# Start-up and per-image schedule rework: whole-K first matmuls, PE warm-up matmuls, first-image tap matrices in group pairs, and re-timed statistics and tap chain on all engines

A Trainium2 kernel in raw Bass, reviewed for correctness before it was run.

## The reference

~~~python
import numpy as np
import jax
import jax.numpy as jnp
def _softmax(x, axis=-1):
    return jax.nn.softmax(x, axis=axis)
def _gelu(x):
    return jax.nn.gelu(x, approximate=True)
def _silu(x):
    return jax.nn.silu(x)
def _sigmoid(x):
    return jax.nn.sigmoid(x)
def _layernorm(x, axis=-1, eps=1e-05):
    m = jnp.mean(x, axis=axis, keepdims=True)
    v = jnp.var(x, axis=axis, keepdims=True)
    return (x - m) / jnp.sqrt(v + eps)
def _scatter_add(tgt, idx, src, axis=0):
    return tgt.at[idx].add(src)
def _segment_sum(src, seg, n):
    return jax.ops.segment_sum(src, seg, n)
kernel_name = 'mk_conv_preact_d1_conv_nchw64_r2_b7154a'
def setup_inputs(seed: int=0):
    np.random.seed(seed)
    _w = jnp.asarray
    def _rec_inputs():
        import jax
        import jax.numpy as jnp
        _gk = jax.random.key(seed)
        x = -7.109e-05 + 0.9999 * jax.random.normal(jax.random.fold_in(_gk, 1), (16, 32, 128, 128), jnp.float32)
        return x
    x = _rec_inputs()
    def _L0_conv_setup():
        import jax, jax.numpy as jnp
        from jax import lax
        import numpy as np
        B, C, H, W = (16, 32, 128, 128)
        K = 3
        PAD = (K - 1) // 2
        key = jax.random.key(seed)
        ks = jax.random.split(key, 5)
        x = jax.random.normal(ks[0], (B, C, H, W), dtype=jnp.float32)
        w1 = jax.random.normal(ks[1], (C * K * K, C), dtype=jnp.float32) * 0.1
        b1 = jax.random.normal(ks[2], (C * K * K,), dtype=jnp.float32) * 0.1
        fscale = jax.random.normal(ks[3], (C,), dtype=jnp.float32) * 0.1
        conv_bias = jax.random.normal(ks[4], (C,), dtype=jnp.float32) * 0.1
        return {'x': x, 'w1': w1, 'b1': b1, 'fscale': fscale, 'conv_bias': conv_bias}
    _L0_conv_all = _L0_conv_setup()
    _L0_conv_in = {k: v for k, v in _L0_conv_all.items() if k in ('w1', 'b1', 'fscale', 'conv_bias')}
    del _L0_conv_all
    return {'x': x, 'L0_conv_w1': _L0_conv_in['w1'], 'L0_conv_b1': _L0_conv_in['b1'], 'L0_conv_fscale': _L0_conv_in['fscale'], 'L0_conv_conv_bias': _L0_conv_in['conv_bias']}
def reference(x, L0_conv_w1, L0_conv_b1, L0_conv_fscale, L0_conv_conv_bias):
    import jax
    import jax.numpy as jnp
    def _L0_conv_ref(x, w1, b1, fscale, conv_bias):
        import jax, jax.numpy as jnp
        from jax import lax
        import numpy as np
        B, C, H, W = (16, 32, 128, 128)
        K = 3
        PAD = (K - 1) // 2
        b, c, h, w = x.shape
        avg = x.mean(axis=(2, 3))
        dyn = avg @ w1.T + b1
        wk = jax.nn.sigmoid(dyn).reshape(b * c, 1, K, K)
        xf = x.reshape(1, b * c, h, w)
        y = lax.conv_general_dilated(xf, wk, window_strides=(1, 1), padding=[(PAD, PAD), (PAD, PAD)], feature_group_count=b * c, dimension_numbers=('NCHW', 'OIHW', 'NCHW'))
        y = y.reshape(b, c, h, w) + conv_bias[None, :, None, None]
        fs = fscale[None, :, None, None]
        return (x - y) * fs * x + y
    def _gn(v, G=32, eps=1e-05):
        B_, C_, H_, W_ = v.shape
        g = v.reshape(B_, G, C_ // G, H_, W_)
        m = jnp.mean(g, axis=(2, 3, 4), keepdims=True)
        s = jnp.var(g, axis=(2, 3, 4), keepdims=True)
        return ((g - m) / jnp.sqrt(s + eps)).reshape(v.shape)
    def _ln_c(v, eps=1e-06):
        m = jnp.mean(v, axis=1, keepdims=True)
        s = jnp.var(v, axis=1, keepdims=True)
        return (v - m) / jnp.sqrt(s + eps)
    def _ln_t(v, eps=1e-05):
        m = jnp.mean(v, axis=-1, keepdims=True)
        s = jnp.var(v, axis=-1, keepdims=True)
        return (v - m) / jnp.sqrt(s + eps)
    def _to_tokens(v):
        B_, C_, H_, W_ = v.shape
        return v.reshape(B_, C_, H_ * W_).transpose(0, 2, 1)
    def _from_tokens(t, like):
        B_, C_, H_, W_ = like.shape
        return t.transpose(0, 2, 1).reshape(B_, C_, H_, W_)
    x = x + _L0_conv_ref(_gn(x), L0_conv_w1, L0_conv_b1, L0_conv_fscale, L0_conv_conv_bias)
    return x
_drawn_inputs = setup_inputs
def setup_inputs(seed=0):
    import zlib
    import numpy as np
    out = dict(_drawn_inputs(seed))
    spreads = {}
    factors = {}
    for name, (base, spread) in spreads.items():
        noise = np.random.default_rng([zlib.crc32(name.encode()), seed]).standard_normal(out[name].shape)
        drawn = base * np.exp(spread * noise) if base else spread * noise
        out[name] = jnp.asarray(drawn.astype(out[name].dtype))
    for name, factor in factors.items():
        out[name] = (out[name] * factor).astype(out[name].dtype)
    return out
~~~

## The kernel before

This version passed the check below.

~~~python
from contextlib import ExitStack
import numpy as np
import concourse.bass as bass
from concourse import mybir
F32 = mybir.dt.float32
ALU = mybir.AluOpType
ACT = mybir.ActivationFunctionType
AX_X = mybir.AxisListType.X
B, C, H, W = 16, 32, 128, 128
TAPS = 3
PARITIES, ROWS, SLOTS = 2, 16, 4
HALF = ROWS * SLOTS
PARTS = PARITIES * HALF
GROUPS = C // SLOTS
STEP = ROWS - 2
BLOCKS = (H - 2) // STEP
COLS = W // PARITIES
STRIDE = COLS + 2
SPAN = BLOCKS * COLS
BANK = 512
BANKS = 2
CUT = 5
START = BANK - CUT * COLS
LAID = BLOCKS * STRIDE
CONV_TILES = 3
LAG = 1
START_AHEAD, AHEAD = 4, 6
PIECES = ((0, 1), (1, BLOCKS))
IMAGE = H * W
EPS = 1e-5
TINY = 1e-18
SETS = TAPS * TAPS
KEPT = TAPS + 1
MATRICES = GROUPS * KEPT + 1
TRIPLES = HALF // TAPS
XBUFS, OBUFS = 5, 2
LOADS = 2
STORES = 2
FIRST_LOADS = 4
PAIR = 2
PAIRS = GROUPS // PAIR
INPUTS = TAPS * C + TAPS
_AT = {}
_N = 0
for _name, _width in (("average", PARTS), ("band", HALF), ("centre", GROUPS * SETS),
                      ("spread", INPUTS), ("phase", PARTS), ("own", SLOTS), ("counts", 1)):
    _AT[_name] = (_N, _N + _width)
    _N += _width
CONST_COLS = _N
def place():
    p = np.arange(PARTS)
    return p // HALF, p % HALF // SLOTS, p % SLOTS
def phases():
    _, row, slot = place()
    return (row + slot) % TAPS
def constants():
    parity, row, slot = place()
    phase = phases()
    own = slot[:, None] == np.arange(SLOTS)[None, :]
    same = slot[:, None] == slot[None, :]
    c = np.zeros((PARTS, CONST_COLS), np.float32)
    def put(name, value):
        a, b = _AT[name]
        c[:value.shape[0], a:b] = value.reshape(value.shape[0], -1)
    new = np.where(row < ROWS - STEP, COLS, SPAN).astype(np.float32) / np.float32(IMAGE)
    put("average", same * new[:, None])
    put("counts", (row >= ROWS - STEP).astype(np.float32))
    m = np.arange(HALF)
    band = ((slot[:, None] == m % SLOTS) & (np.abs(row[:, None] - m // SLOTS) <= 1)).astype(np.float32)
    put("band", band)
    centre = np.zeros((PARTS, GROUPS, TAPS, TAPS), np.float32)
    for p in range(PARTS):
        centre[p, :, 1, phase[p]] = -1.0
    put("centre", centre)
    spread = np.zeros((PARTS, INPUTS), np.float32)
    for ph in range(TAPS):
        giver = (parity == 0) & (row == ph)
        spread[:, ph * C:(ph + 1) * C] = np.repeat(own & giver[:, None], GROUPS, axis=1)
        spread[:, TAPS * C + ph] = giver & (slot == 0)
    put("spread", spread)
    put("phase", row[:, None] == phase[None, :])
    put("own", own.astype(np.float32))
    return c
def lay_out_weights(w1, b1, fscale, conv_bias):
    _, _, slot = place()
    w = w1.reshape(SLOTS, GROUPS, TAPS, TAPS, SLOTS, GROUPS)
    b = b1.reshape(SLOTS, GROUPS, TAPS, TAPS)
    wr = np.zeros((TAPS, SLOTS, GROUPS, GROUPS, TAPS, TAPS, SLOTS), np.float32)
    br = np.zeros((TAPS, GROUPS, TAPS, TAPS, SLOTS), np.float32)
    for ph in range(TAPS):
        for q in range(TAPS):
            kh = (ph - q + 1) % TAPS
            for k in range(TAPS):
                wr[ph, :, :, :, k, q, :] = w[:, :, kh, TAPS - 1 - k].transpose(2, 3, 1, 0)
                br[ph, :, k, q, :] = b[:, :, kh, TAPS - 1 - k].transpose(1, 0)
    wr = np.concatenate([wr.reshape(TAPS * C, -1), br.reshape(TAPS, -1)])
    gate = np.stack([fscale.reshape(SLOTS, GROUPS)[slot], conv_bias.reshape(SLOTS, GROUPS)[slot]], axis=1)
    return wr, np.ascontiguousarray(gate.reshape(PARTS, -1))
def lay_out_image(x):
    v = x.reshape(B, SLOTS, GROUPS, H, COLS, PARITIES)
    laid = np.zeros((B, PARITIES, ROWS, SLOTS, GROUPS, BLOCKS, STRIDE), np.float32)
    for k in range(BLOCKS):
        rows = v[:, :, :, STEP * k:STEP * k + ROWS]
        laid[:, :, :, :, :, k, 1:1 + COLS] = rows.transpose(0, 5, 3, 1, 2, 4)
    return laid.reshape(B, PARTS, GROUPS * LAID)
def gather_image(laid):
    v = np.asarray(laid).reshape(B, PARITIES, ROWS, SLOTS, GROUPS, BLOCKS, COLS)
    out = np.empty((B, SLOTS, GROUPS, H, COLS, PARITIES), np.float32)
    for k in range(BLOCKS):
        first = 0 if k == 0 else 1
        last = ROWS if k == BLOCKS - 1 else ROWS - 1
        out[:, :, :, STEP * k + first:STEP * k + last] = v[:, :, first:last, :, :, k].transpose(0, 3, 4, 2, 5, 1)
    return out.reshape(B, C, H, W)
def build(nc, x, w1r, gate, const, out):
    with ExitStack() as ctx:
        def sb(name, shape, dt=F32):
            return ctx.enter_context(nc.sbuf_tensor(name, shape, dt))
        def ps(name, shape):
            return ctx.enter_context(nc.psum_tensor(name, shape, F32))
        def sem(name):
            return ctx.enter_context(nc.semaphore(name))
        cst = sb("cst", [PARTS, CONST_COLS])
        w1s = sb("w1s", [INPUTS, GROUPS * SETS * SLOTS])
        gates = sb("gates", [PARTS, 2, GROUPS])
        ones = sb("ones", [PARTS, GROUPS * 2])
        minus_half = sb("minus_half", [PARTS, GROUPS])
        eps = sb("eps", [PARTS, GROUPS])
        above = sb("above", [PARTS, GROUPS])
        below = sb("below", [PARTS, GROUPS])
        usable = sb("usable", [PARTS, GROUPS])
        stand_in = sb("stand_in", [PARTS, GROUPS])
        neg_fs = sb("neg_fs", [PARTS, GROUPS])
        neg_f = sb("neg_f", [PARTS, GROUPS])
        inv_neg_f = sb("inv_neg_f", [PARTS, GROUPS])
        warm = sb("warm", [PARTS, 1])
        def const_of(name):
            a, b = _AT[name]
            return cst[:, a:b]
        xs = sb("xs", [PARTS, XBUFS, GROUPS, BLOCKS, STRIDE])
        taps = sb("taps", [PARTS, 2, MATRICES * HALF])
        outs = sb("outs", [PARTS, OBUFS, GROUPS, SPAN])
        linear = sb("linear", [PARTS, GROUPS, SPAN])
        pieces = sb("pieces", [PARTS, 2, GROUPS, len(PIECES), 6])
        row_stats = sb("row_stats", [PARTS, 2, GROUPS, 2])
        neg_mean = sb("neg_mean", [PARTS, 2, GROUPS])
        moments = sb("moments", [PARTS, 2, GROUPS])
        square = sb("square", [PARTS, GROUPS])
        zstats = sb("zstats", [PARTS, 2, GROUPS])
        numbers = sb("numbers", [PARTS, 2, 3, GROUPS])
        VAR, G1, R = range(3)
        roots = sb("roots", [PARTS, 2, GROUPS])
        beta = sb("beta", [PARTS, 2, GROUPS])
        bias_part = sb("bias_part", [PARTS, GROUPS])
        one_more = sb("one_more", [PARTS, GROUPS])
        gain = sb("gain", [PARTS, 2, GROUPS])
        offset = sb("offset", [PARTS, 2, GROUPS])
        avg = sb("avg", [PARTS, GROUPS])
        avg_cols = sb("avg_cols", [PARTS, INPUTS])
        avg_rows = sb("avg_rows", [INPUTS, PARTS])
        own_dyn = sb("own_dyn", [PARTS, GROUPS * SETS, SLOTS])
        dyn = sb("dyn", [PARTS, GROUPS * SETS])
        sig = sb("sig", [PARTS, GROUPS * SETS])
        less_one = sb("less_one", [PARTS, GROUPS * SETS])
        tap = sb("tap", [PARTS, GROUPS, SETS])
        conv_ps = ps("conv_ps", [128, CONV_TILES, BANKS * BANK])
        stat_ps = ps("stat_ps", [128, 512])
        dyn_ps = ps("dyn_ps", [128, 512])
        band_ps = dyn_ps[:, 320:320 + HALF]
        mean_ps = stat_ps[:, 0:GROUPS]
        zstats_ps = stat_ps[:, GROUPS:3 * GROUPS]
        avg_ps = stat_ps[0:INPUTS, 128:128 + PARTS]
        first_loaded = [sem(f"first_loaded{k}") for k in range(FIRST_LOADS)]
        x_loaded = [[sem(f"x_loaded{b}_{h}") for h in range(LOADS)] for b in range(XBUFS)]
        outs_free = [sem(f"outs_free{b}") for b in range(OBUFS)]
        params_loaded = sem("params_loaded")
        consts_loaded = sem("consts_loaded")
        ones_set = sem("ones_set")
        edges_zeroed = sem("edges_zeroed")
        table_loaded = sem("table_loaded")
        sides_ready = sem("sides_ready")
        usable_ready = sem("usable_ready")
        parts_ready = sem("parts_ready")
        neg_f_ready = sem("neg_f_ready")
        inv_ready = sem("inv_ready")
        last_columns_set = sem("last_columns_set")
        pieces_done = sem("pieces_done")
        counted_ready = sem("counted_ready")
        rows_done = sem("rows_done")
        mean_half = sem("mean_half")
        mean_done = sem("mean_done")
        neg_mean_ready = sem("neg_mean_ready")
        dev_ready = sem("dev_ready")
        square_ready = sem("square_ready")
        moments_ready = sem("moments_ready")
        zstats_half = sem("zstats_half")
        zstats_done = sem("zstats_done")
        zstats_copied = sem("zstats_copied")
        var_ready = sem("var_ready")
        r_ready = sem("r_ready")
        g1_ready = sem("g1_ready")
        roots_ready = sem("roots_ready")
        beta_ready = sem("beta_ready")
        bias_ready = sem("bias_ready")
        constants_set = sem("constants_set")
        centred_ready = sem("centred_ready")
        avg_ready = sem("avg_ready")
        avg_cols_ready = sem("avg_cols_ready")
        avg_rows_done = sem("avg_rows_done")
        avg_rows_ready = sem("avg_rows_ready")
        dyn_half = sem("dyn_half")
        dyn_done = sem("dyn_done")
        own_dyn_ready = sem("own_dyn_ready")
        dyn_ready = sem("dyn_ready")
        sig_ready = sem("sig_ready")
        less_one_ready = sem("less_one_ready")
        tap_ready = sem("tap_ready")
        gain_ready = sem("gain_ready")
        matrices_ready = sem("matrices_ready")
        even_done = sem("even_done")
        conv_done = sem("conv_done")
        product_ready = sem("product_ready")
        linear_ready = sem("linear_ready")
        out_ready = sem("out_ready")
        last_ready = sem("last_ready")
        block = ctx.enter_context(nc.Block())
        def at_least(eng, s, value):
            if value > 0:
                eng.wait_ge(s, value)
        def wait_for_x(eng, i, g):
            if i == 0:
                per = GROUPS // FIRST_LOADS
                eng.wait_ge(first_loaded[g // per], 16)
            else:
                eng.wait_ge(x_loaded[i % XBUFS][g // (GROUPS // LOADS)], 16 * (i // XBUFS + (i % XBUFS > 0)))
        @block.sync
        def _(sp):
            def load(i):
                per = GROUPS // LOADS
                for h in range(LOADS):
                    if i >= XBUFS:
                        sp.wait_ge(product_ready, GROUPS * (i - XBUFS) + per * (h + 1))
                        sp.wait_ge(linear_ready, GROUPS * (i - XBUFS) + per * (h + 1))
                    sp.dma_start(xs[:, i % XBUFS, per * h:per * (h + 1)].rearrange("p g k w -> p (g k w)"),
                                 x[i][:, per * h * LAID:per * (h + 1) * LAID]).then_inc(x_loaded[i % XBUFS][h], 16)
            def load_first():
                per = GROUPS // FIRST_LOADS
                for k in range(FIRST_LOADS):
                    sp.dma_start(xs[:, 0, per * k:per * (k + 1)].rearrange("p g k w -> p (g k w)"),
                                 x[0][:, per * k * LAID:per * (k + 1) * LAID]).then_inc(first_loaded[k], 16)
            def store(i, first, count):
                sp.dma_start(out[i][:, first * SPAN:(first + count) * SPAN],
                             outs[:, i % OBUFS, first:first + count].rearrange("p g n -> p (g n)")
                             ).then_inc(outs_free[i % OBUFS], 16)
            load_first()
            sp.dma_start(cst[:], const).then_inc(consts_loaded, 16)
            sp.dma_start(w1s[:], w1r).then_inc(params_loaded, 16)
            sp.dma_start(gates[:].rearrange("p a g -> p (a g)"), gate).then_inc(params_loaded, 16)
            for i in range(1, XBUFS):
                load(i)
            for i in range(B - 1):
                per = PAIRS // STORES
                for h in range(STORES):
                    sp.wait_ge(out_ready, PAIRS * i + per * (h + 1))
                    store(i, h * per * PAIR, per * PAIR)
                if i + XBUFS < B:
                    load(i + XBUFS)
            for k in range(PAIRS - 1):
                sp.wait_ge(out_ready, PAIRS * (B - 1) + k + 1)
                store(B - 1, k * PAIR, PAIR)
            for k in range(PAIR):
                sp.wait_ge(last_ready, k + 1)
                store(B - 1, (PAIRS - 1) * PAIR + k, 1)
            sp.wait_ge(outs_free[0], 16 * STORES * (B // 2))
            sp.wait_ge(outs_free[1], 16 * STORES * (B // 2 - 1) + 16 * (PAIRS - 1 + PAIR))
        @block.tensor
        def _(pe):
            pe.wait_ge(consts_loaded, 16)
            def mean_even(j):
                pe.wait_ge(rows_done, j + 1)
                nc.tensor.matmul(mean_ps, const_of("average")[0:HALF], row_stats[0:HALF, j % 2, :, 0],
                                 start=True, stop=False).then_inc(mean_half, 1)
            def mean_odd(j):
                pe.wait_ge(mean_half, j + 1)
                nc.tensor.matmul(mean_ps, const_of("average")[HALF:], row_stats[HALF:, j % 2, :, 0],
                                 start=False, stop=True).then_inc(mean_done, 1)
            def spread_even(j):
                pe.wait_ge(moments_ready, j + 1)
                nc.tensor.matmul(zstats_ps, const_of("average")[0:HALF], moments[0:HALF].rearrange("p a g -> p (a g)"),
                                 start=True, stop=False).then_inc(zstats_half, 1)
            def spread_odd(j):
                pe.wait_ge(zstats_half, j + 1)
                nc.tensor.matmul(zstats_ps, const_of("average")[HALF:], moments[HALF:].rearrange("p a g -> p (a g)"),
                                 start=False, stop=True).then_inc(zstats_done, 1)
            def averages(j):
                pe.wait_ge(avg_cols_ready, j + 1)
                nc.tensor.matmul(avg_ps, avg_cols[0:HALF], const_of("phase")[0:HALF],
                                 start=True, stop=True).then_inc(avg_rows_done, 1)
            def dynamics_first(j):
                pe.wait_ge(constants_set, 1)
                at_least(pe, matrices_ready, 2 * j)
                pe.wait_ge(avg_rows_ready, j + 1)
                nc.tensor.matmul(dyn_ps[:, 0:GROUPS * SETS * SLOTS], avg_rows[0:HALF], w1s[0:HALF],
                                 start=True, stop=False).then_inc(dyn_half, 1)
            def dynamics_second(j):
                pe.wait_ge(dyn_half, j + 1)
                nc.tensor.matmul(dyn_ps[:, 0:GROUPS * SETS * SLOTS], avg_rows[HALF:], w1s[HALF:],
                                 start=False, stop=True).then_inc(dyn_done, 1)
            banks = [(i, g, h) for i in range(B) for g in range(GROUPS) for h in range(BANKS)]
            def bank_of(i, g, h):
                a, b = ((START, BANK), (BANK, START + SPAN))[h]
                return conv_ps[:, (GROUPS * i + g) % CONV_TILES, a:b]
            def columns(i, g, h, parity, shift):
                a, b = ((0, CUT), (CUT, BLOCKS))[h]
                return xs[HALF * parity:HALF * (parity + 1), i % XBUFS, g, a:b, 1 + shift:1 + shift + COLS]
            def pair(i, g, parity, first):
                at = (KEPT * g + first) * HALF
                return taps[HALF * parity:HALF * (parity + 1), i % 2, at:at + 2 * HALF]
            def even_side(i, g, h):
                nc.tensor.matmul(bank_of(i, g, h), pair(i, g, 0, 0), columns(i, g, h, 0, 1),
                                 start=False, stop=False).then_inc(even_done, 1)
            def even_centre(i, g, h):
                nc.tensor.matmul(bank_of(i, g, h), pair(i, g, 0, 2), columns(i, g, h, 0, 0), start=True, stop=False)
            def odd_centre(i, g, h):
                pe.wait_ge(even_done, BANKS * (GROUPS * i + g) + h + 1)
                nc.tensor.matmul(bank_of(i, g, h), pair(i, g, 1, 1), columns(i, g, h, 1, 0), start=False, stop=False)
            def odd_side(i, g, h):
                mm = nc.tensor.matmul(bank_of(i, g, h), pair(i, g, 1, 3), columns(i, g, h, 1, -1), start=False, stop=True)
                if h == BANKS - 1:
                    mm.then_inc(conv_done, 1)
            def chain(i, at):
                j = i + 1
                late = j < 3
                if j < B:
                    if at == (3 if late else 0):
                        averages(j)
                    if at == (5 if late else 2):
                        dynamics_first(j)
                    if at == (6 if late else 3):
                        dynamics_second(j)
                j = i + 2
                late = j < 3
                if j < B:
                    if at == (10 if late else 7):
                        mean_even(j)
                    if at == (11 if late else 8):
                        mean_odd(j)
                    if at == (14 if late else 11):
                        spread_even(j)
                    if at == (15 if late else 12):
                        spread_odd(j)
            mean_even(0)
            mean_odd(0)
            spread_even(0)
            spread_odd(0)
            pe.wait_ge(last_columns_set, 1)
            averages(0)
            pe.wait_ge(params_loaded, 32)
            dynamics_first(0)
            dynamics_second(0)
            mean_even(1)
            mean_odd(1)
            spread_even(1)
            spread_odd(1)
            for n, (i, g, h) in enumerate(banks):
                chain(i, BANKS * g + h)
                if g == 0 and h == 0:
                    pe.wait_ge(matrices_ready, 2 * (i + 1))
                if h == 0:
                    pe.wait_ge(centred_ready, GROUPS * i + g + 1)
                    at_least(pe, product_ready, GROUPS * i + g - CONV_TILES + 1)
                even_centre(i, g, h)
                if n >= LAG:
                    odd_centre(*banks[n - LAG])
                even_side(i, g, h)
                if n >= LAG:
                    odd_side(*banks[n - LAG])
            for late in banks[-LAG:]:
                odd_centre(*late)
                odd_side(*late)
        @block.vector
        def _(dve):
            def bn(j, g):
                wait_for_x(dve, j, g)
                for k, (a, b) in enumerate(PIECES):
                    ins = nc.vector.bn_stats(pieces[:, j % 2, g, k, :], xs[:, j % XBUFS, g, a:b, 1:1 + COLS])
                ins.then_inc(pieces_done, 1)
            def rows(j):
                dve.wait_ge(pieces_done, GROUPS * (j + 1))
                dve.wait_ge(counted_ready, j + 1)
                for g in range(GROUPS):
                    ins = nc.vector.bn_aggr(row_stats[:, j % 2, g, :], pieces[:, j % 2, g].rearrange("p h s -> p (h s)"))
                ins.then_inc(rows_done, 1)
            def own_taps(j):
                dve.wait_ge(dyn_done, j + 1)
                nc.vector.tensor_tensor(own_dyn[:], dyn_ps[:, 0:GROUPS * SETS * SLOTS].rearrange("p (a c) -> p a c", c=SLOTS),
                                        const_of("own").unsqueeze(1).to_broadcast([PARTS, GROUPS * SETS, SLOTS]),
                                        ALU.mult).then_inc(own_dyn_ready, 1)
                dve.wait_ge(own_dyn_ready, j + 1)
                nc.vector.tensor_reduce(dyn[:], own_dyn[:], AX_X, ALU.add).then_inc(dyn_ready, 1)
            def matrices(j):
                dve.wait_ge(tap_ready, j + 1)
                at_least(dve, conv_done, GROUPS * (j - 1))
                shape = [PARTS, GROUPS, TAPS, TRIPLES, TAPS]
                kept = taps[:, j % 2, HALF:].rearrange("p (g k m) -> p g k m", k=KEPT, m=HALF)[:, :, 0:TAPS]
                values = tap[:].rearrange("p g (k q) -> p g k q", q=TAPS)
                nc.vector.tensor_tensor(
                    kept[:, :, :, 0:TRIPLES * TAPS].rearrange("p g k (a q) -> p g k a q", q=TAPS),
                    band_ps[:, 0:TRIPLES * TAPS].rearrange("p (a q) -> p a q", q=TAPS).unsqueeze(1).unsqueeze(1).to_broadcast(shape),
                    values.unsqueeze(3).to_broadcast(shape), ALU.mult).then_inc(matrices_ready, 1)
                nc.vector.tensor_tensor(
                    kept[:, :, :, HALF - 1],
                    band_ps[:, HALF - 1:HALF].unsqueeze(1).to_broadcast([PARTS, GROUPS, TAPS]),
                    values[:, :, :, (HALF - 1) % TAPS], ALU.mult).then_inc(matrices_ready, 1)
            def product(i, g):
                n = GROUPS * i + g
                if g == 0:
                    dve.wait_ge(beta_ready, i + 1)
                    at_least(dve, outs_free[i % OBUFS], 16 * STORES * (i // OBUFS))
                dve.wait_ge(conv_done, n + 1)
                nc.vector.scalar_tensor_tensor(
                    out=outs[:, i % OBUFS, g].rearrange("p (k w) -> p k w", w=COLS),
                    in0=xs[:, i % XBUFS, g, :, 1:1 + COLS], scalar=beta[:, i % 2, g:g + 1],
                    in1=conv_ps[:, n % CONV_TILES, START:START + SPAN].rearrange("p (k w) -> p k w", w=COLS),
                    op0=ALU.add, op1=ALU.mult).then_inc(product_ready, 1)
            def add_last(g):
                dve.wait_ge(product_ready, GROUPS * (B - 1) + g + 1)
                dve.wait_ge(linear_ready, GROUPS * (B - 1) + g + 1)
                tile = outs[:, (B - 1) % OBUFS, g]
                nc.vector.tensor_tensor(tile, tile, linear[:, g], ALU.add).then_inc(last_ready, 1)
            for g in range(GROUPS):
                bn(0, g)
            dve.wait_ge(consts_loaded, 16)
            nc.vector.tensor_copy(band_ps, const_of("band")).then_inc(constants_set, 1)
            rows(0)
            nc.vector.tensor_copy(avg_cols[:, TAPS * C:], const_of("spread")[:, TAPS * C:]).then_inc(last_columns_set, 1)
            dve.wait_ge(neg_f_ready, 1)
            nc.vector.reciprocal(inv_neg_f[:], neg_f[:]).then_inc(inv_ready, 1)
            for g in range(GROUPS):
                bn(1, g)
            own_taps(0)
            rows(1)
            dve.wait_ge(edges_zeroed, 4)
            matrices(0)
            for g in range(START_AHEAD):
                bn(2, g)
            def bn_ahead(j, first, last):
                if j < B:
                    for g in range(first, last):
                        bn(j, g)
            for i in range(B):
                nxt, stats = i + 1 < B, i + 2 < B
                if i == 0:
                    for g in range(START_AHEAD):
                        bn(2, START_AHEAD + g)
                        product(0, g)
                    own_taps(1)
                    rows(2)
                    bn(3, 0)
                    product(0, 4)
                    bn(3, 1)
                    product(0, 5)
                    bn(3, 2)
                    matrices(1)
                    product(0, 6)
                    bn(3, 3)
                    product(0, 7)
                    for g in range(4, AHEAD):
                        bn(3, g)
                else:
                    bn_ahead(i + 2, AHEAD, AHEAD + 1)
                    product(i, 0)
                    bn_ahead(i + 2, AHEAD + 1, GROUPS)
                    product(i, 1)
                    if nxt and i > 1:
                        own_taps(i + 1)
                    bn_ahead(i + 3, 0, 1)
                    product(i, 2)
                    if stats:
                        rows(i + 2)
                    bn_ahead(i + 3, 1, 2)
                    product(i, 3)
                    if nxt and i == 1:
                        own_taps(i + 1)
                    bn_ahead(i + 3, 2, 3)
                    product(i, 4)
                    if nxt and i > 1:
                        matrices(i + 1)
                    bn_ahead(i + 3, 3, 4)
                    product(i, 5)
                    bn_ahead(i + 3, 4, 5)
                    if nxt and i == 1:
                        matrices(i + 1)
                    product(i, 6)
                    bn_ahead(i + 3, 5, AHEAD)
                    if i == B - 1:
                        add_last(GROUPS - 2)
                    product(i, 7)
            add_last(GROUPS - 1)
        @block.scalar
        def _(act):
            act.wait_ge(ones_set, 1)
            nc.scalar.activation(warm[:], ones[:, 0:1], ACT.Sigmoid).then_inc(table_loaded, 1)
            act.wait_ge(table_loaded, 1)
            def negative_mean(j):
                act.wait_ge(mean_done, j + 1)
                nc.scalar.activation(neg_mean[:, j % 2], mean_ps, ACT.Identity, scale=-1.0).then_inc(neg_mean_ready, 1)
            def centre(j, g):
                act.wait_ge(neg_mean_ready, j + 1)
                wait_for_x(act, j, g)
                nc.scalar.activation(xs[:, j % XBUFS, g, :, 1:1 + COLS], xs[:, j % XBUFS, g, :, 1:1 + COLS], ACT.Identity,
                                     bias=neg_mean[:, j % 2, g:g + 1]).then_inc(centred_ready, 1)
            def copy_stats(j):
                act.wait_ge(zstats_done, j + 1)
                nc.scalar.activation(zstats[:].rearrange("p a g -> p (a g)"), zstats_ps, ACT.Identity).then_inc(zstats_copied, 1)
            def copy_averages(j):
                act.wait_ge(avg_rows_done, j + 1)
                nc.scalar.activation(avg_rows[:], avg_ps, ACT.Identity).then_inc(avg_rows_ready, 1)
            def sigmoid(j):
                act.wait_ge(dyn_ready, j + 1)
                nc.scalar.activation(sig[:], dyn[:], ACT.Sigmoid).then_inc(sig_ready, 1)
            def linear_part(i, g):
                n = GROUPS * i + g
                if g == 0:
                    act.wait_ge(gain_ready, 2 * (i + 1))
                if g % PAIR == 0:
                    at_least(act, out_ready, PAIRS * (i - 1) + g // PAIR + 1)
                act.wait_ge(centred_ready, n + 1)
                nc.scalar.activation(linear[:, g], xs[:, i % XBUFS, g, :, 1:1 + COLS], ACT.Identity,
                                     bias=offset[:, i % 2, g:g + 1], scale=gain[:, i % 2, g:g + 1]).then_inc(linear_ready, 1)
            def count(j):
                act.wait_ge(consts_loaded, 16)
                act.wait_ge(pieces_done, GROUPS * (j + 1))
                nc.scalar.activation(pieces[:, j % 2, :, 1], pieces[:, j % 2, :, 1], ACT.Identity,
                                     scale=const_of("counts")).then_inc(counted_ready, 1)
            count(0)
            negative_mean(0)
            centre(0, 0)
            copy_stats(0)
            centre(0, 1)
            centre(0, 2)
            copy_averages(0)
            centre(0, 3)
            centre(0, 4)
            sigmoid(0)
            count(1)
            for g in range(5, GROUPS):
                centre(0, g)
            negative_mean(1)
            copy_stats(1)
            for i in range(B):
                nxt, stats = i + 1 < B, i + 2 < B
                for g in range(GROUPS):
                    if nxt and g == (2 if i < 2 else 0):
                        copy_averages(i + 1)
                    if nxt and g == (4 if i < 2 else 3):
                        sigmoid(i + 1)
                    if stats and g == (4 if i == 0 else 1):
                        count(i + 2)
                    if stats and g == (6 if i == 0 else 5):
                        negative_mean(i + 2)
                    linear_part(i, g)
                    if nxt:
                        centre(i + 1, g)
                    if stats and g == (7 if i == 0 else 6):
                        copy_stats(i + 2)
        @block.gpsimd
        def _(pool):
            nc.gpsimd.memset(ones[:], 1.0).then_inc(ones_set, 1)
            nc.gpsimd.memset(minus_half[:], -0.5).then_inc(ones_set, 1)
            nc.gpsimd.memset(eps[:], EPS).then_inc(ones_set, 1)
            for k in range(2):
                zeros = taps[:, k, 0:GROUPS * KEPT * HALF].rearrange("p (g k m) -> p g k m", k=KEPT, m=HALF)[:, :, 0]
                nc.gpsimd.memset(zeros, 0.0).then_inc(edges_zeroed, 1)
                nc.gpsimd.memset(taps[:, k, GROUPS * KEPT * HALF:], 0.0).then_inc(edges_zeroed, 1)
            pool.wait_ge(params_loaded, 32)
            nc.gpsimd.tensor_scalar(neg_fs[:], gates[:, 0], -1.0, None, ALU.mult).then_inc(sides_ready, 1)
            nc.gpsimd.tensor_scalar(above[:], gates[:, 0], TINY, None, ALU.is_ge).then_inc(sides_ready, 1)
            nc.gpsimd.tensor_scalar(below[:], gates[:, 0], -TINY, None, ALU.is_le).then_inc(sides_ready, 1)
            pool.wait_ge(sides_ready, 3)
            nc.gpsimd.tensor_tensor(usable[:], above[:], below[:], ALU.add).then_inc(usable_ready, 1)
            pool.wait_ge(usable_ready, 1)
            nc.gpsimd.tensor_tensor(neg_fs[:], neg_fs[:], usable[:], ALU.mult).then_inc(parts_ready, 1)
            nc.gpsimd.tensor_scalar(stand_in[:], usable[:], TINY, -TINY, ALU.mult, ALU.add).then_inc(parts_ready, 1)
            pool.wait_ge(parts_ready, 2)
            nc.gpsimd.tensor_tensor(neg_f[:], neg_fs[:], stand_in[:], ALU.add).then_inc(neg_f_ready, 1)
            pool.wait_ge(ones_set, 3)
            pool.wait_ge(consts_loaded, 16)
            pool.wait_ge(neg_f_ready, 1)
            pool.wait_ge(inv_ready, 1)
            def deviation(j):
                n = numbers[:, j % 2]
                pool.wait_ge(zstats_copied, j + 1)
                nc.gpsimd.tensor_tensor(n[:, VAR], zstats[:, 1], eps[:], ALU.add).then_inc(var_ready, 1)
                pool.wait_ge(var_ready, j + 1)
                nc.gpsimd.tensor_tensor(n[:, R], n[:, VAR], minus_half[:], ALU.pow).then_inc(r_ready, 1)
            def second_moments(j):
                pool.wait_ge(rows_done, j + 1)
                pool.wait_ge(neg_mean_ready, j + 1)
                nc.gpsimd.tensor_tensor(moments[:, 0], row_stats[:, j % 2, :, 0], neg_mean[:, j % 2],
                                        ALU.add).then_inc(dev_ready, 1)
                pool.wait_ge(dev_ready, j + 1)
                nc.gpsimd.tensor_tensor(square[:], moments[:, 0], moments[:, 0], ALU.mult).then_inc(square_ready, 1)
                pool.wait_ge(square_ready, j + 1)
                nc.gpsimd.tensor_tensor(moments[:, 1], row_stats[:, j % 2, :, 1], square[:], ALU.add).then_inc(moments_ready, 1)
            def average_columns(j):
                pool.wait_ge(r_ready, j + 1)
                nc.gpsimd.tensor_tensor(avg[:], zstats[:, 0], numbers[:, j % 2, R], ALU.mult).then_inc(avg_ready, 1)
                pool.wait_ge(avg_ready, j + 1)
                nc.gpsimd.tensor_tensor(avg_cols[:, 0:TAPS * C].rearrange("p (a g) -> p a g", g=GROUPS),
                                        const_of("spread")[:, 0:TAPS * C].rearrange("p (a g) -> p a g", g=GROUPS),
                                        avg[:].unsqueeze(1).to_broadcast([PARTS, TAPS * SLOTS, GROUPS]),
                                        ALU.mult).then_inc(avg_cols_ready, 1)
            def scales(j):
                n = numbers[:, j % 2]
                nc.gpsimd.tensor_tensor(n[:, G1], neg_f[:], n[:, R], ALU.mult).then_inc(g1_ready, 1)
                nc.gpsimd.tensor_tensor(one_more[:], n[:, R], ones[:, 0:GROUPS], ALU.add).then_inc(bias_ready, 1)
                nc.gpsimd.tensor_tensor(offset[:, j % 2], gates[:, 1], neg_mean[:, j % 2], ALU.subtract).then_inc(gain_ready, 1)
                pool.wait_ge(g1_ready, j + 1)
                nc.gpsimd.tensor_tensor(roots[:], n[:, VAR:G1 + 1], n[:, R].unsqueeze(1).to_broadcast([PARTS, 2, GROUPS]),
                                        ALU.mult).then_inc(roots_ready, 1)
                nc.gpsimd.tensor_tensor(bias_part[:], n[:, G1], gates[:, 1], ALU.mult).then_inc(bias_ready, 1)
                pool.wait_ge(roots_ready, j + 1)
                nc.gpsimd.tensor_tensor(beta[:, j % 2], roots[:, 0], inv_neg_f[:], ALU.mult).then_inc(beta_ready, 1)
                pool.wait_ge(bias_ready, 2 * (j + 1))
                nc.gpsimd.tensor_tensor(gain[:, j % 2], bias_part[:], one_more[:], ALU.add).then_inc(gain_ready, 1)
            def scaled_taps(j):
                pool.wait_ge(sig_ready, j + 1)
                nc.gpsimd.tensor_tensor(less_one[:], sig[:], const_of("centre"), ALU.add).then_inc(less_one_ready, 1)
                pool.wait_ge(less_one_ready, j + 1)
                at_least(pool, matrices_ready, 2 * j)
                nc.gpsimd.tensor_tensor(tap[:], less_one[:].rearrange("p (g t) -> p g t", g=GROUPS),
                                        roots[:, 1].unsqueeze(2).to_broadcast([PARTS, GROUPS, SETS]),
                                        ALU.mult).then_inc(tap_ready, 1)
            def add_pair(i, k):
                n = GROUPS * i + PAIR * (k + 1)
                pool.wait_ge(product_ready, n)
                pool.wait_ge(linear_ready, n)
                tile = outs[:, i % OBUFS, PAIR * k:PAIR * (k + 1)].rearrange("p g n -> p (g n)")
                nc.gpsimd.tensor_tensor(tile, tile, linear[:, PAIR * k:PAIR * (k + 1)].rearrange("p g n -> p (g n)"),
                                        ALU.add).then_inc(out_ready, 1)
            second_moments(0)
            deviation(0)
            average_columns(0)
            scales(0)
            scaled_taps(0)
            second_moments(1)
            deviation(1)
            average_columns(1)
            for i in range(B):
                nxt, stats = i + 1 < B, i + 2 < B
                if nxt:
                    scales(i + 1)
                add_pair(i, 0)
                if nxt and i > 1:
                    scaled_taps(i + 1)
                if stats and i > 0:
                    second_moments(i + 2)
                add_pair(i, 1)
                if nxt and i < 2:
                    scaled_taps(i + 1)
                if stats and i == 0:
                    second_moments(i + 2)
                if stats and i > 0:
                    deviation(i + 2)
                    average_columns(i + 2)
                add_pair(i, 2)
                if stats and i == 0:
                    deviation(i + 2)
                    average_columns(i + 2)
                if i < B - 1:
                    add_pair(i, 3)
def kernel(x, L0_conv_w1, L0_conv_b1, L0_conv_fscale, L0_conv_conv_bias):
    from concourse import bacc
    from concourse.bass_utils import run_bass_kernel_spmd
    w1r, gate = lay_out_weights(np.asarray(L0_conv_w1), np.asarray(L0_conv_b1), np.asarray(L0_conv_fscale),
                                np.asarray(L0_conv_conv_bias))
    arrays = {"x": lay_out_image(np.asarray(x)), "w1r": w1r, "gate": gate, "const": constants()}
    nc = bacc.Bacc("TRN2", target_bir_lowering=False, num_devices=1)
    ins = [nc.dram_tensor(n, a.shape, mybir.dt.from_np(a.dtype), kind="ExternalInput").ap() for n, a in arrays.items()]
    out = nc.dram_tensor("out", (B, PARTS, GROUPS * SPAN), F32, kind="ExternalOutput").ap()
    build(nc, *ins, out)
    return gather_image(run_bass_kernel_spmd(nc, [arrays], core_ids=[0]).results[0]["out"])
~~~

## The change

The change shortens the start and smooths the steady state. The prelude's mean, spread and dynamics matmuls contract over all partitions at once, and filler matmuls keep the PE clock up while it waits. The first image's band matrices are built two groups at a time, so convolution can begin before all of them exist. The statistics and tap steps of later images move to new slots in each engine's stream, and `matrix_steps` restates the `matrices_ready` counts.

~~~diff
--- before.py
+++ after.py
@@ -23,8 +23,9 @@
 START = BANK - CUT * COLS
 LAID = BLOCKS * STRIDE
 CONV_TILES = 3
 LAG = 1
+WARM = 240
 START_AHEAD, AHEAD = 4, 6
 PIECES = ((0, 1), (1, BLOCKS))
 IMAGE = H * W
 EPS = 1e-5
@@ -225,8 +226,10 @@
         block = ctx.enter_context(nc.Block())
         def at_least(eng, s, value):
             if value > 0:
                 eng.wait_ge(s, value)
+        def matrix_steps(images):
+            return 0 if images == 0 else 1 + PAIRS + 2 * (images - 1)
         def wait_for_x(eng, i, g):
             if i == 0:
                 per = GROUPS // FIRST_LOADS
                 eng.wait_ge(first_loaded[g // per], 16)
@@ -279,31 +282,44 @@
                 pe.wait_ge(rows_done, j + 1)
                 nc.tensor.matmul(mean_ps, const_of("average")[0:HALF], row_stats[0:HALF, j % 2, :, 0],
                                  start=True, stop=False).then_inc(mean_half, 1)
             def mean_odd(j):
-                pe.wait_ge(mean_half, j + 1)
+                pe.wait_ge(mean_half, j - 1)
                 nc.tensor.matmul(mean_ps, const_of("average")[HALF:], row_stats[HALF:, j % 2, :, 0],
                                  start=False, stop=True).then_inc(mean_done, 1)
             def spread_even(j):
                 pe.wait_ge(moments_ready, j + 1)
                 nc.tensor.matmul(zstats_ps, const_of("average")[0:HALF], moments[0:HALF].rearrange("p a g -> p (a g)"),
                                  start=True, stop=False).then_inc(zstats_half, 1)
             def spread_odd(j):
-                pe.wait_ge(zstats_half, j + 1)
+                pe.wait_ge(zstats_half, j)
                 nc.tensor.matmul(zstats_ps, const_of("average")[HALF:], moments[HALF:].rearrange("p a g -> p (a g)"),
                                  start=False, stop=True).then_inc(zstats_done, 1)
+            def mean_whole(j):
+                pe.wait_ge(rows_done, j + 1)
+                nc.tensor.matmul(mean_ps, const_of("average"), row_stats[:, j % 2, :, 0],
+                                 start=True, stop=True).then_inc(mean_done, 1)
+            def spread_whole(j):
+                pe.wait_ge(moments_ready, j + 1)
+                nc.tensor.matmul(zstats_ps, const_of("average"), moments[:].rearrange("p a g -> p (a g)"),
+                                 start=True, stop=True).then_inc(zstats_done, 1)
+            def dynamics_whole(j):
+                pe.wait_ge(constants_set, 1)
+                pe.wait_ge(avg_rows_ready, j + 1)
+                nc.tensor.matmul(dyn_ps[:, 0:GROUPS * SETS * SLOTS], avg_rows[:], w1s[:],
+                                 start=True, stop=True).then_inc(dyn_done, 1)
             def averages(j):
                 pe.wait_ge(avg_cols_ready, j + 1)
                 nc.tensor.matmul(avg_ps, avg_cols[0:HALF], const_of("phase")[0:HALF],
                                  start=True, stop=True).then_inc(avg_rows_done, 1)
             def dynamics_first(j):
                 pe.wait_ge(constants_set, 1)
-                at_least(pe, matrices_ready, 2 * j)
+                at_least(pe, matrices_ready, matrix_steps(j))
                 pe.wait_ge(avg_rows_ready, j + 1)
                 nc.tensor.matmul(dyn_ps[:, 0:GROUPS * SETS * SLOTS], avg_rows[0:HALF], w1s[0:HALF],
                                  start=True, stop=False).then_inc(dyn_half, 1)
             def dynamics_second(j):
-                pe.wait_ge(dyn_half, j + 1)
+                pe.wait_ge(dyn_half, j)
                 nc.tensor.matmul(dyn_ps[:, 0:GROUPS * SETS * SLOTS], avg_rows[HALF:], w1s[HALF:],
                                  start=False, stop=True).then_inc(dyn_done, 1)
             banks = [(i, g, h) for i in range(B) for g in range(GROUPS) for h in range(BANKS)]
             def bank_of(i, g, h):
@@ -328,44 +344,53 @@
                 if h == BANKS - 1:
                     mm.then_inc(conv_done, 1)
             def chain(i, at):
                 j = i + 1
-                late = j < 3
                 if j < B:
-                    if at == (3 if late else 0):
+                    late = 3 if j <= 2 else 0
+                    if at == 3 + late:
                         averages(j)
-                    if at == (5 if late else 2):
+                    if at == 5 + late:
                         dynamics_first(j)
-                    if at == (6 if late else 3):
+                    if at == 6 + late:
                         dynamics_second(j)
+                if i == 0 and at == 1:
+                    spread_even(1)
+                if i == 0 and at == 2:
+                    spread_odd(1)
+                if i == 1 and at == 0:
+                    spread_odd(2)
                 j = i + 2
-                late = j < 3
                 if j < B:
-                    if at == (10 if late else 7):
+                    late = 3 if j == 2 else 0
+                    if at == 8 + late:
                         mean_even(j)
-                    if at == (11 if late else 8):
+                    if at == 9 + late:
                         mean_odd(j)
-                    if at == (14 if late else 11):
+                    if at == 12 + late:
                         spread_even(j)
-                    if at == (15 if late else 12):
+                    if at == 13 + late:
                         spread_odd(j)
-            mean_even(0)
-            mean_odd(0)
-            spread_even(0)
-            spread_odd(0)
+            def keep_warm(count):
+                for _ in range(count):
+                    nc.tensor.matmul(conv_ps[:, CONV_TILES - 1, BANK:BANK + WARM], const_of("average")[0:HALF],
+                                     cst[0:HALF, 0:WARM], start=True, stop=True)
+            mean_whole(0)
+            spread_whole(0)
+            keep_warm(3)
             pe.wait_ge(last_columns_set, 1)
             averages(0)
             pe.wait_ge(params_loaded, 32)
-            dynamics_first(0)
-            dynamics_second(0)
-            mean_even(1)
-            mean_odd(1)
-            spread_even(1)
-            spread_odd(1)
+            dynamics_whole(0)
+            keep_warm(2)
+            mean_whole(1)
+            keep_warm(1)
             for n, (i, g, h) in enumerate(banks):
                 chain(i, BANKS * g + h)
-                if g == 0 and h == 0:
-                    pe.wait_ge(matrices_ready, 2 * (i + 1))
+                if i == 0 and g % PAIR == 0 and h == 0:
+                    pe.wait_ge(matrices_ready, 1 + g // PAIR + 1)
+                if i > 0 and g == 0 and h == 0:
+                    pe.wait_ge(matrices_ready, matrix_steps(i + 1))
                 if h == 0:
                     pe.wait_ge(centred_ready, GROUPS * i + g + 1)
                     at_least(pe, product_ready, GROUPS * i + g - CONV_TILES + 1)
                 even_centre(i, g, h)
@@ -396,22 +421,33 @@
                                         const_of("own").unsqueeze(1).to_broadcast([PARTS, GROUPS * SETS, SLOTS]),
                                         ALU.mult).then_inc(own_dyn_ready, 1)
                 dve.wait_ge(own_dyn_ready, j + 1)
                 nc.vector.tensor_reduce(dyn[:], own_dyn[:], AX_X, ALU.add).then_inc(dyn_ready, 1)
+            def kept_of(j):
+                return taps[:, j % 2, HALF:].rearrange("p (g k m) -> p g k m", k=KEPT, m=HALF)[:, :, 0:TAPS]
+            def whole_triples(j, first, last):
+                shape = [PARTS, last - first, TAPS, TRIPLES, TAPS]
+                values = tap[:, first:last].rearrange("p g (k q) -> p g k q", q=TAPS)
+                nc.vector.tensor_tensor(
+                    kept_of(j)[:, first:last, :, 0:TRIPLES * TAPS].rearrange("p g k (a q) -> p g k a q", q=TAPS),
+                    band_ps[:, 0:TRIPLES * TAPS].rearrange("p (a q) -> p a q", q=TAPS).unsqueeze(1).unsqueeze(1).to_broadcast(shape),
+                    values.unsqueeze(3).to_broadcast(shape), ALU.mult).then_inc(matrices_ready, 1)
+            def last_column(j):
+                values = tap[:].rearrange("p g (k q) -> p g k q", q=TAPS)
+                nc.vector.tensor_tensor(
+                    kept_of(j)[:, :, :, HALF - 1],
+                    band_ps[:, HALF - 1:HALF].unsqueeze(1).to_broadcast([PARTS, GROUPS, TAPS]),
+                    values[:, :, :, (HALF - 1) % TAPS], ALU.mult).then_inc(matrices_ready, 1)
             def matrices(j):
                 dve.wait_ge(tap_ready, j + 1)
                 at_least(dve, conv_done, GROUPS * (j - 1))
-                shape = [PARTS, GROUPS, TAPS, TRIPLES, TAPS]
-                kept = taps[:, j % 2, HALF:].rearrange("p (g k m) -> p g k m", k=KEPT, m=HALF)[:, :, 0:TAPS]
-                values = tap[:].rearrange("p g (k q) -> p g k q", q=TAPS)
-                nc.vector.tensor_tensor(
-                    kept[:, :, :, 0:TRIPLES * TAPS].rearrange("p g k (a q) -> p g k a q", q=TAPS),
-                    band_ps[:, 0:TRIPLES * TAPS].rearrange("p (a q) -> p a q", q=TAPS).unsqueeze(1).unsqueeze(1).to_broadcast(shape),
-                    values.unsqueeze(3).to_broadcast(shape), ALU.mult).then_inc(matrices_ready, 1)
-                nc.vector.tensor_tensor(
-                    kept[:, :, :, HALF - 1],
-                    band_ps[:, HALF - 1:HALF].unsqueeze(1).to_broadcast([PARTS, GROUPS, TAPS]),
-                    values[:, :, :, (HALF - 1) % TAPS], ALU.mult).then_inc(matrices_ready, 1)
+                whole_triples(j, 0, GROUPS)
+                last_column(j)
+            def first_matrices():
+                dve.wait_ge(tap_ready, 1)
+                last_column(0)
+                for k in range(PAIRS):
+                    whole_triples(0, PAIR * k, PAIR * (k + 1))
             def product(i, g):
                 n = GROUPS * i + g
                 if g == 0:
                     dve.wait_ge(beta_ready, i + 1)
@@ -439,9 +475,9 @@
                 bn(1, g)
             own_taps(0)
             rows(1)
             dve.wait_ge(edges_zeroed, 4)
-            matrices(0)
+            first_matrices()
             for g in range(START_AHEAD):
                 bn(2, g)
             def bn_ahead(j, first, last):
                 if j < B:
@@ -449,15 +485,17 @@
                         bn(j, g)
             for i in range(B):
                 nxt, stats = i + 1 < B, i + 2 < B
                 if i == 0:
-                    for g in range(START_AHEAD):
+                    for g in range(START_AHEAD - 1):
                         bn(2, START_AHEAD + g)
                         product(0, g)
-                    own_taps(1)
+                    bn(2, GROUPS - 1)
+                    product(0, 3)
                     rows(2)
                     bn(3, 0)
                     product(0, 4)
+                    own_taps(1)
                     bn(3, 1)
                     product(0, 5)
                     bn(3, 2)
                     matrices(1)
@@ -470,27 +508,27 @@
                     bn_ahead(i + 2, AHEAD, AHEAD + 1)
                     product(i, 0)
                     bn_ahead(i + 2, AHEAD + 1, GROUPS)
                     product(i, 1)
+                    bn_ahead(i + 3, 0, 1)
+                    if stats:
+                        rows(i + 2)
+                    product(i, 2)
                     if nxt and i > 1:
                         own_taps(i + 1)
-                    bn_ahead(i + 3, 0, 1)
-                    product(i, 2)
-                    if stats:
-                        rows(i + 2)
                     bn_ahead(i + 3, 1, 2)
                     product(i, 3)
-                    if nxt and i == 1:
-                        own_taps(i + 1)
                     bn_ahead(i + 3, 2, 3)
                     product(i, 4)
                     if nxt and i > 1:
                         matrices(i + 1)
+                    if i == 1:
+                        own_taps(2)
                     bn_ahead(i + 3, 3, 4)
                     product(i, 5)
                     bn_ahead(i + 3, 4, 5)
-                    if nxt and i == 1:
-                        matrices(i + 1)
+                    if i == 1:
+                        matrices(2)
                     product(i, 6)
                     bn_ahead(i + 3, 5, AHEAD)
                     if i == B - 1:
                         add_last(GROUPS - 2)
@@ -545,24 +583,31 @@
             count(1)
             for g in range(5, GROUPS):
                 centre(0, g)
             negative_mean(1)
-            copy_stats(1)
             for i in range(B):
                 nxt, stats = i + 1 < B, i + 2 < B
                 for g in range(GROUPS):
-                    if nxt and g == (2 if i < 2 else 0):
+                    if nxt and g == (4 if i < 2 else 2):
                         copy_averages(i + 1)
-                    if nxt and g == (4 if i < 2 else 3):
+                    if stats and g == (5 if i == 0 else 3):
+                        count(i + 2)
+                    if nxt and i > 1 and g == 5:
                         sigmoid(i + 1)
-                    if stats and g == (4 if i == 0 else 1):
-                        count(i + 2)
-                    if stats and g == (6 if i == 0 else 5):
+                    if stats and i > 0 and g == 6:
                         negative_mean(i + 2)
+                    if i < 2 and g == 7:
+                        sigmoid(i + 1)
+                    if i == 0 and g == 7:
+                        negative_mean(2)
                     linear_part(i, g)
                     if nxt:
                         centre(i + 1, g)
-                    if stats and g == (7 if i == 0 else 6):
+                    if i == 0 and g == 1:
+                        copy_stats(1)
+                    if i == 1 and g == 0:
+                        copy_stats(2)
+                    if stats and i > 0 and g == 7:
                         copy_stats(i + 2)
         @block.gpsimd
         def _(pool):
             nc.gpsimd.memset(ones[:], 1.0).then_inc(ones_set, 1)
@@ -626,9 +671,9 @@
             def scaled_taps(j):
                 pool.wait_ge(sig_ready, j + 1)
                 nc.gpsimd.tensor_tensor(less_one[:], sig[:], const_of("centre"), ALU.add).then_inc(less_one_ready, 1)
                 pool.wait_ge(less_one_ready, j + 1)
-                at_least(pool, matrices_ready, 2 * j)
+                at_least(pool, matrices_ready, matrix_steps(j))
                 nc.gpsimd.tensor_tensor(tap[:], less_one[:].rearrange("p (g t) -> p g t", g=GROUPS),
                                         roots[:, 1].unsqueeze(2).to_broadcast([PARTS, GROUPS, SETS]),
                                         ALU.mult).then_inc(tap_ready, 1)
             def add_pair(i, k):
@@ -654,20 +699,20 @@
                 if nxt and i > 1:
                     scaled_taps(i + 1)
                 if stats and i > 0:
                     second_moments(i + 2)
+                if i < 2:
+                    scaled_taps(i + 1)
                 add_pair(i, 1)
-                if nxt and i < 2:
-                    scaled_taps(i + 1)
-                if stats and i == 0:
-                    second_moments(i + 2)
+                if i == 0:
+                    second_moments(2)
                 if stats and i > 0:
                     deviation(i + 2)
                     average_columns(i + 2)
                 add_pair(i, 2)
-                if stats and i == 0:
-                    deviation(i + 2)
-                    average_columns(i + 2)
+                if i == 0:
+                    deviation(2)
+                    average_columns(2)
                 if i < B - 1:
                     add_pair(i, 3)
 def kernel(x, L0_conv_w1, L0_conv_b1, L0_conv_fscale, L0_conv_conv_bias):
     from concourse import bacc
~~~

## The check

The check is the build for the chip, then a run in the instruction-level simulator with its race detector on. The run must end, and the outputs must be finite and agree with the reference within bounds. The ways it can end:

A. it passes
B. a data race: two accesses to the same memory (SBUF, PSUM or DRAM) that nothing orders, a PSUM bank conflict among them
C. a semaphore race: a wait that different increments can meet, or an increment or clear that is not ordered with a wait and can change what the wait sees
D. deadlock or hang: instructions wait on each other for ever, whether the build finds the cycle, the simulator stops, or the run times out
E. NaN or inf turns up in an output or on the way
F. wrong values: finite, but they differ from the reference by more than the check allows
G. a read of memory that was never written or still holds another tile's data, or an access out of bounds
H. the build refuses the kernel: no space, an operand or instruction that the hardware rules do not allow, or a check of the builder such as low-precision accumulation
I. the chip stops the program with an error

## The review, before the run

**Semaphore counts.**
- `matrices_ready`: `first_matrices` gives 1 + 4 = 5, and each later `matrices(j)` gives 2. `matrix_steps(1)` = 5, `(2)` = 7 and `(16)` = 35, and the total is 5 + 15·2 = 35. The PE, `dynamics_first` and `scaled_taps` all use the helper.
- `mean_half`: only `mean_even(j)` with j ≥ 2 increments it, so it reads j−1 after `mean_even(j)`. `mean_odd` waits for `j - 1`.
- `zstats_half`: `spread_even` starts at j = 1, and the wait is `j`. `dyn_half` is the same.
- `mean_done`, `zstats_done` and `dyn_done` still rise once per image, because the whole forms increment them for image 0 (and for image 1's mean).
- With `late` = 3, `spread_odd(2)` would fall on position 16, which does not exist. `if i == 1 and at == 0: spread_odd(2)` supplies it. Every j from 0 to 15 appears once on PE and once on ACT.

**First-image matrices.** Group g reads matrices 4g to 4g+4. Pair k writes 8k+1..8k+3 and 8k+5..8k+7. The last read of the preceding pair, `odd_side(2k-1)`, stops at matrix 8k, a zero edge. PE waits for `1 + g // PAIR + 1`, which covers `last_column(0)` and pairs 0..k. Edge zeros are ordered through `edges_zeroed` on DVE. The sliced access patterns merge to the same dimensions as before.

**Warm-up matmuls.** They write `conv_ps[:, 2, 512:752]`, inside one bank, with 240 fp32 columns. Nothing reads it before `even_centre(0,2,1)` restarts it with `start=True`. Both use K rows 0–63, so this is PE program order, as with `even_centre` then `even_side`. The odd rows wait on `even_done`. `cst` has 496 finite columns, and PE waits on `consts_loaded` first.

**stat_ps bank (PE writes, ACT reads).**
- `negative_mean(j)` precedes `spread(j)` through `moments_ready`.
- `copy_stats(j)` precedes `averages(j)` through `avg_cols_ready`.
- `copy_averages(j)` precedes `mean(j+1)` because `dynamics` waits on `avg_rows_ready`. At i = 1, position 8, `dynamics_first(2)` is coded ahead of `mean_even(3)`, so this still holds.

**dyn_ps bank.** `dynamics_whole(0)` follows `constants_set`. Later writes wait until all matrices of the preceding image have read `band_ps`.

**Single buffers.**
- `moments`, `zstats` and `avg_cols`: Pool rewrites or releases each only after the preceding image's chain has returned through `zstats_copied`.
- `avg_rows`, `dyn`, `sig` and `tap` are closed through `matrices_ready`.
- `neg_mean[:, i%2]` is rewritten after `linear_part(i,0)` has waited `gain_ready` 2(i+1).
- - In the steady branch (i ≥ 1) `bn(i+3,0)` precedes `rows(i+2)`, but they use opposite parities of `pieces`.
- `row_stats` reuse is ordered by `beta_ready` before `product(i,0)`.

**Deadlock, the least trusted place.** Images 0 to 2 were walked in full.
- PE stops at `spread_even(1)` for `negative_mean(1)`, which needs only `mean_whole(1)`.
- ACT's `copy_stats(1)` after group 1 needs PE position 2, which has no product wait.
- `dynamics_first(1)` at position 8 needs `copy_averages(1)` before `linear_part(0,4)`. That needs `averages(1)` at position 6.
- `count(2)` needs `bn(2,7)`, after `product(0,2)`; its conv finishes at position 6.
- `sigmoid(1)` needs `own_taps(1)` after `product(0,4)`, finished at position 10. `scaled_taps(1)` then releases `matrices(1)` before `product(0,6)`.
- `spread_even(2)` needs `second_moments(2)`, after `add_pair(0,1)`. `product(0,7)` needs PE at (1,0,0), which needs `matrices_ready` 7, already reached.
- In image 1, `second_moments(3)` needs `negative_mean(3)` at ACT group 6, whose `out_ready` waits belong to Pool's finished image 0. `scaled_taps(2)` needs `sigmoid(2)` at group 7, after `product(1,4)`.
- The steady order (positions 3, 5, 6, 8, 9, 12, 13) closes the same way. The last two images drop their steps through `nxt` and `stats`.

**Shapes and numerics.** K = 128 and K = 99 matmuls are legal, and all 99 rows of `avg_rows` and `w1s` are written. The sums are the same apart from rounding order.

A 0.88, B 0.04, C 0.01, D 0.03, E 0.005, F 0.015, G 0.005, H 0.01, I 0.005

Forecast: A

## The result

The version passed the check. It also gave the right result on a Trainium2 chip.

## Which parts matter

Each of these was run through the same check:

- the change without its part at lines 358 to 443 (from `dynamics_first(0)`) of the kernel before: failed with a data race ("PsumBankConflict: PSUM bank conflict (core 0): PE WRITE(dyn_ps) and the earlier PE WRITE(dyn_ps) both use PSUM bank 7, partitions 0-31, and nothing orders them: the earlier instruction is PE instruction #7 and engine PE is only synchronized with PE instructions through #6. PSUM collision: two Tensor Engine matmuls from different row tiles (stationary operands at SBUF partitions 0 and 64, tiling mode 64x128) write the same PSUM bank quadrant (partitions 0-127 and 0-127) without ordering. The PE array runs different row tiles of one tiling mode concurrentl")

## Why

**The lowered half waits.** This is the riskiest edit, and the left-out run bears on it. The first-half and second-half matmuls have stationary operands at SBUF partitions 0 and 64, so they are different row tiles. Both write one PSUM bank, so PE program order is not enough and a wait or an explicit drain must sit between them. The lower counts hold only because the whole-K forms skip the half semaphores:

- `mean_half` rises only in `mean_even(j)` for j ≥ 2, to j−1. `mean_odd` waits for `j - 1`.
- `zstats_half` and `dyn_half` rise first for j = 1, to j. Their second halves wait for `j`.

In the run without the part from `dynamics_first(0)` to `matrices(0)`, the old split calls for image 0 met the new wait `pe.wait_ge(dyn_half, j)`. At j = 0 that waits for nothing. The tool reported two unordered PE writes in `dyn_ps`, with PE instruction #7 as the earlier one and synchronisation only through #6.

Counting matmuls from 1, the new prelude gives `mean_whole(0)` 1, `spread_whole(0)` 2, `keep_warm(3)` 3 to 5 and `averages(0)` 6. `dynamics_first(0)` is then 7 and `dynamics_second(0)` is 8. The wait on `avg_rows_ready` explains the "through #6". In the complete change, `dynamics_whole(0)` contracts all 99 rows in one matmul, so no pair exists to order.

The opposite slip, keeping `j + 1`, would make `mean_odd(2)` wait for 3 when `mean_half` stands at 1. PE would hang there (not run).

**Row tiles between steps.** A second half is followed later by a partition-0 matmul in the same bank.

- `mean_odd` to `spread_even`: `mean_done`, `neg_mean_ready`, `moments_ready`.
- `spread_odd` to `averages`: `zstats_done`, `zstats_copied`, `r_ready`, `avg_cols_ready`.
- `dynamics_second` to the next `dynamics_first`: `matrix_steps(j)`, reached only after DVE has used the result.

The open pair `spread_even(2)` and `spread_odd(2)` straddles the end of image 0. Only convolution matmuls, in other banks, stand between them, so no `start=True` clears its bits.

**First image's matrices.** `last_column(0)` counts 1 and the four pairs bring it to 5. PE waits for `1 + g // PAIR + 1`, which is 2, 3, 4 and 5 at g = 0, 2, 4 and 6. The widest read, `odd_side` of an odd group, ends in the zero matrix that follows the group, which no pair writes. A wait one lower would let PE read a pair while DVE writes it (not run). Leaving `2 * j` in `dynamics_first` would weaken image 1's own wait to 2, but PE has by then waited for `product_ready` 1 at group 3, and DVE raises that after all of `first_matrices`, so the reads of `band_ps` would still come first (not run).

**Warm-up matmuls.** They fill columns 512 to 751 of conv tile 2, inside one bank. Nothing reads it before `even_centre(0, 2, 1)` restarts it. They use the stationary rows 0 to 63, as `even_centre` does, so they make no new row-tile pair there.

**Moved steps.** The finished run shows that the new order of the ACT, Pool, DVE and PE steps closes without a cycle.

**Not settled.** The left-out part also holds the pairwise matrices and their waits, and only its first failure is shown. The re-timing and the warm-up were not tested separately. No timing is shown, so whether the change is faster is open.

## On a chip

The version also gave the right result on a Trainium2 chip, so correctness there rests on that run. The Trainium skill's page "PSUM — Partial Sum Buffer" says that row tiles colliding in one bank and quadrant raise an error, or silently give wrong sums when the matmuls are only one or two columns wide, and it measured the error from four columns up; the half matmuls here are 8, 16 and 288 columns wide, so a collision after a slipped half wait falls in the range where the error was measured. Whether the filler matmuls keep the PE clock up is shown by nothing here.

## The review in hindsight

The forecast A was right. The step that decided it was the count of the half semaphores: "only `mean_even(j)` with j ≥ 2 increments it, so it reads j−1 after `mean_even(j)`", with the same for `zstats_half` and `dyn_half`. The left-out run shows, for `dyn_half`, that the lowered wait and the whole-K call belong together.

One real gap: the review counted the half waits but did not say what they guard. Its sections on `stat_ps` and `dyn_ps` treat PE against ACT and DVE, and pass over PE against PE from different row tiles, which is what the tool reported. Row tiles come up only for the warm-up matmuls and `even_done`. The paths from a second half to the next partition-0 matmul were not listed either, although the semaphores it quoted cover them.

The deadlock walk, named as the least trusted place, was borne out by the finished run.

## What to carry to other kernels

When a change replaces some trips of a split matmul pair with one whole-K matmul, recount the semaphore between the halves for each trip that is still split, and check that no split call remains for a trip whose wait has become zero. Two matmuls of one tiling mode whose stationary operands start at SBUF partitions 0 and 64 need a wait or an explicit drain between them when they write the same PSUM bank quadrant; PE program order does not order them for the checker. Treat the lowered wait and the changed calls as one edit, since the lowered wait without the changed call gave a bank conflict here.
